# A change to a kernel

A Trainium2 kernel in raw Bass. Each change is traced through the code before it is run; then its result is given, and at the end why.

## The inputs

From the reference program:

~~~python
kernel_name = 'mk_prb_d2_jaxref_r8_89f004'
~~~

The reference program's inputs, by name, type and shape:

~~~text
L0_attn_x: float32 [2, 1024, 128]
L0_attn_bv_q: float32 [16, 8]
L0_attn_bv_k: float32 [16, 8]
L0_attn_bv_v: float32 [16, 8]
L0_ffn_gw: float32 [128, 32]
L0_ffn_gb: float32 [32]
L0_ffn_w1: float32 [32, 128, 64]
L0_ffn_b1: float32 [32, 64]
L0_ffn_w3: float32 [32, 128, 64]
L0_ffn_b3: float32 [32, 64]
L0_ffn_w2: float32 [32, 64, 128]
L0_ffn_b2: float32 [32, 128]
L0_ffn_sw1: float32 [128, 128]
L0_ffn_sb1: float32 [128]
L0_ffn_sw3: float32 [128, 128]
L0_ffn_sb3: float32 [128]
L0_ffn_sw2: float32 [128, 128]
L0_ffn_sb2: float32 [128]
L1_attn_pos_emb_k: float32 [256, 8]
L1_attn_Wq: float32 [128, 128]
L1_attn_Wk: float32 [128, 128]
L1_attn_Wv: float32 [128, 128]
L1_attn_Wproj: float32 [128, 128]
L1_ffn_gate_w: float32 [16, 128]
L1_ffn_gate_bias: float32 [16]
L1_ffn_gate_proj: float32 [16, 176, 128]
L1_ffn_up_proj: float32 [16, 176, 128]
L1_ffn_down_proj: float32 [16, 128, 176]
L1_ffn_shared_gate_w: float32 [352, 128]
L1_ffn_shared_up_w: float32 [352, 128]
L1_ffn_shared_down_w: float32 [128, 352]
~~~

## The kernel

This version passes the check below. Parts that the changes do not touch are left out, as marked.

~~~python
from contextlib import ExitStack
import concourse.bass as bass
from concourse import mybir
F32 = mybir.dt.float32
F32R = mybir.dt.float32r
BF16 = mybir.dt.bfloat16
U32 = mybir.dt.uint32
ALU = mybir.AluOpType
ACT = mybir.ActivationFunctionType
AX = mybir.AxisListType
P = 128
B, T, D = 2, 1024, 128
N = B * T
NT = N // P
H, HD = 16, 8
NB = T // P
CH = 512
NC = N // CH
EPS = 1e-5
TERMS = 3
RADIUS = 128
BAND = 3 * P
RELROW = 4 * P
C_ID, C_CAUSAL, C_IOTA, C_TRI8, C_TRI4, C_POW = 0, 128, 256, 288, 352, 368
C_ALL = 384
class Layer:
    def __init__(self, index, experts, group, top_groups, rows):
        self.index, self.E, self.per_group, self.top_groups = index, experts, group, top_groups
        self.G = experts // group
        self.rows = rows
        self.chunks = [min(P, rows - c) for c in range(0, rows, P)]
L0 = Layer(0, 32, 4, 4, 32 * 64 + 128)
L1 = Layer(1, 16, 4, 2, 16 * 176 + 352)
TOP = 4
LO_ROW = 64
def view(ap, *free):
    return bass.AP(ap.tensor, ap.offset, [ap.ap[0], *[list(f) for f in free]])
def f32(ap):
    return ap.bitcast(F32)
def flat(t):
    ap = t[:]
    return ap if len(ap.shape) == 2 else ap.rearrange("p a b -> p (a b)")
class Router:
    def __init__(self, nc, ctx, layer):
        def tile(name, shape, dt=F32):
            return ctx.enter_context(nc.sbuf_tensor(f"r{layer.index}_{name}", shape, dt))
        def sem(name):
            return ctx.enter_context(nc.semaphore(f"r{layer.index}_{name}"))
        self.layer = layer
        E, G = layer.E, layer.G
        self.sc, self.masked = tile("sc", [P, NT, E]), tile("masked", [P, NT, E])
        self.pair, self.gs = tile("pair", [P, 6, NT * G]), tile("gs", [P, NT, G])
# ... lines 53 to 59 left out
def choose(router, sb, dve, then, chosen):
    layer, k = router.layer, router.layer.index
    E, G, PG = layer.E, layer.G, layer.per_group
    sc, masked, pair, gs, cmp_a, cmp_b = router.sc, router.masked, router.pair, router.gs, router.cmp_a, router.cmp_b
# ... lines 64 to 110 left out
        ins = dve.max(top[:, t, :], masked[:, t, :])
# ... lines 112 to 114 left out
        ins = dve.max_index(topi[:, t, :], top[:, t, :], masked[:, t, :])
# ... lines 116 to 139 left out
def weights_turned(router, sb, pe, banks):
    E = router.layer.E
    pe.wait_ge(router.cw_ready, 1)
    for t in range(NT):
        ins = pe.transpose(banks[t // 4][0:E + 1, (t % 4) * P:(t % 4 + 1) * P], router.cw[:, t, :], sb["const"][:, C_ID:C_ID + P])
        if t % 4 == 3:
            ins.then_inc(router.cw_turned, 1)
def weights_hi(router, sb, act, banks):
    E = router.layer.E
    for c in range(NC):
        act.wait_ge(router.cw_turned, c + 1)
        if c == 0:
            act.wait_ge(router.cw_done, 1)
        act.activation(sb["cw_split"][0:E + 1, c * CH:(c + 1) * CH], banks[c][0:E + 1, :], ACT.Copy).then_inc(router.cw_hi_done, 1)
def weights_lo(router, sb, dve, banks):
    E = router.layer.E
    for c in range(NC):
        cols = slice(c * CH, (c + 1) * CH)
        dve.wait_ge(router.cw_hi_done, c + 1)
        dve.tensor_tensor(sb["cw_split"][LO_ROW:LO_ROW + E + 1, cols], banks[c][0:E + 1, :],
                          f32(sb["cw_split"][0:E + 1, cols]), ALU.subtract).then_inc(router.cw_done, 1)
def prepare(nc, d, sb, scr, router):
    layer = router.layer
    k = layer.index
    with ExitStack() as ctx:
        def tile(name, shape, dt=F32):
            return ctx.enter_context(nc.sbuf_tensor(f"{name}_{k}", shape, dt))
        def sem(name):
            return ctx.enter_context(nc.semaphore(f"{name}_{k}"))
        E, G, PG = layer.E, layer.G, layer.per_group
# ... lines 170 to 174 left out
        bank = [ctx.enter_context(nc.psum_tensor(f"bank{i}_{k}", [P, CH], F32)) for i in range(8)]
# ... lines 176 to 195 left out
        def _(sp):
# ... lines 197 to 210 left out
            else:
# ... lines 212 to 216 left out
                for name, hi, lo, order in (("q1", q_hi, q_lo, "hlh"), ("ka", k_hi[0], k_lo[0], "hhl"),
                                            ("kb", k_hi[1], k_lo[1], "hhl")):
                    sp.wait_ge(proj_used, NC if name == "q1" else 2 * NC)
                    for w, part in enumerate(order):
                        src = hi if part == "h" else lo
# ... lines 222 to 225 left out
        def _(pe):
            if k == 1:
# ... lines 228 to 231 left out
                pe.wait_ge(x_ready, NC)
            pe.wait_ge(x_loaded, 32) if k == 0 else None
            pe.wait_ge(xn_ready, 1)
            for t in range(NT):
# ... lines 236 to 249 left out
            if k == 1:
                pe.wait_ge(w_ready, 2)
                n = 0
                for w in range(2):
                    for c in range(NC):
# ... lines 255 to 258 left out
                        pe.matmul(out, w_lo[:, w, :], x_hi[:, cols], start=False, stop=False)
                        pe.matmul(out, w_hi[:, w, :], x_lo[:, cols], start=False, stop=True).then_inc(proj_ready, 1)
                        n += 1
                for t in range(NT):
                    if t % 4 == 0 and t >= 4:
                        pe.wait_ge(proj_used, 2 * NC + t // 4 - 1 if t >= 8 else 2 * NC)
                    out, cols = bank[(7, 5)[t // 4 % 2]][:, (t % 4) * P:(t % 4 + 1) * P], slice(t * P, (t + 1) * P)
                    pe.matmul(out, x_hi[:, cols], w_hi[:, 2, :], start=True, stop=False)
# ... lines 267 to 271 left out
        def _(act):
            for c in range(NC):
                act.wait_ge(turned, c + 1)
                act.activation(x_hi[:, c * CH:(c + 1) * CH], bank[c][:], ACT.Copy).then_inc(hi_ready, 1)
            act.wait_ge(exp_in, 1)
            act.activation(sc[:], sc[:], ACT.Exp if k == 0 else ACT.Sigmoid).then_inc(exp_ready, 1)
            if k == 1:
                for c in range(NC):
                    act.wait_ge(proj_ready, c + 1)
                    act.activation(q_hi[:, c * CH:(c + 1) * CH], bank[5 + c % 2][:], ACT.Copy).then_inc(proj_hi, 1)
        @block.gpsimd
        def _(pool):
            pool.memset(f32(sb["cw_split"][:]), 0.0).then_inc(router.cw_done, 1)
            pool.memset(cw[:, :, E:E + 1], 1.0).then_inc(router.cw_done, 1)
            if k == 0:
                pool.wait_ge(x_loaded, 32)
            pool.wait_ge(var_ready, 1)
            pool.tensor_tensor(stat[:, 3, :], stat[:, 2, :], sb["const"][:, C_POW:C_POW + NT], ALU.pow).then_inc(rstd_ready, 1)
        @block.vector
        def _(dve):
            count = [0]
            def then(ins):
                count[0] += 1
                ins.then_inc(step, 1)
                dve.wait_ge(step, count[0])
            def per_tile(ap):
                return view(ap, [1, NT], [0, D])
# ... lines 299 to 301 left out
            else:
                for c in range(NC):
                    dve.wait_ge(back, c + 1)
                    part = x[:, 4 * c:4 * c + 4, :]
                    dve.tensor_tensor(part, bank[c][:].rearrange("p (t d) -> p t d", d=D), part, ALU.add).then_inc(x_ready, 1)
                dve.wait_ge(x_ready, NC)
            then(dve.tensor_reduce(stat[:, 0, :], x[:], AX.X, ALU.add))
# ... lines 309 to 311 left out
            then(dve.tensor_reduce(stat[:, 0, :], sq[:], AX.X, ALU.add))
            dve.tensor_scalar(stat[:, 2, :], stat[:, 0, :], 1.0 / D, EPS, ALU.mult, ALU.add).then_inc(var_ready, 1)
            dve.wait_ge(loaded, 64)
            then(dve.tensor_copy(gw_hi[:], gw[:]))
# ... lines 316 to 375 left out
def sigmoid_attention(nc, d, sb, scr, router):
    SCALE = 4.0 * HD ** -0.5
    HALF, QUARTER = T // 2, T // 4
    PAIRS = B * H // 2
    K3 = TERMS * HD
    PER = 12
    SLOTS = PER * PAIRS
    KEPT = 12
    HELD, LAG = 9, 3
    with ExitStack() as ctx:
        def tile(name, shape, dt=F32):
            return ctx.enter_context(nc.sbuf_tensor("a0_" + name, shape, dt))
        def sem(name):
            return ctx.enter_context(nc.semaphore("a0_" + name))
# ... lines 390 to 393 left out
        duo = [ctx.enter_context(nc.psum_tensor(f"a0_duo{i}", [P, 2, HALF], F32)) for i in range(3)]
        acc = [ctx.enter_context(nc.psum_tensor(f"a0_acc{i}", [P, CH], F32)) for i in range(2)]
# ... lines 396 to 399 left out
        banks = [duo[c // 2][:, c % 2, :] for c in range(NC)]
        def wait(eng, s, value):
            if value > 0:
                eng.wait_ge(s, value)
        def rows(pair, hd):
            g = 2 * (pair % 2) + hd
            return slice(32 * g, 32 * g + K3)
        def home(pair):
            return pair // 2 % 2
        def place(n):
            pair, i = n // PER, n % PER
            return (pair, 1, i) if i < NB else (pair, 0, i - NB)
        def first_column(n):
            pair, x, kt = place(n)
            return max(kt * P - x * HALF, 0)
        def on_diagonal(n):
            pair, x, kt = place(n)
            return kt >= 4 * x
        def diagonals(n):
            return sum(on_diagonal(i) for i in range(n))
        def group(n):
            pair, x, kt = place(n)
            return 2 * pair + 1 - x
        def last_of(h):
            return PER * (h // 2) + (NB, PER)[h % 2]
        block = ctx.enter_context(nc.Block())
        @block.sync
        def _(sp):
            def load(pair, hd):
                sp.dma_start(f32(qs[rows(pair, hd), home(pair), :]), scr["q0h"][:, 2 * pair + hd]).then_inc(qk_loaded[pair % 4], 16)
                sp.dma_start(f32(ks[rows(pair, hd), home(pair), :]), scr["k0h"][:, 2 * pair + hd]).then_inc(qk_loaded[pair % 4], 16)
            def store(h, hd):
                pair, x = h // 2, 1 - h % 2
                for c in range(2):
                    at = x * HALF + c * QUARTER
                    sp.dma_start(scr["y0h"][2 * pair + hd, :, at:at + QUARTER],
                                 ys[32 * (2 * hd + c):32 * (2 * hd + c) + HD, h % 2, :]).then_inc(y_stored[h % 2], 16)
# ... lines 437 to 453 left out
        def _(pool):
            pool.memset(vs[:], 0.0).then_inc(cleared, 1)
            pool.wait_ge(cleared, 1)
            def copy_v(pair):
                if pair >= 2:
                    pool.wait_ge(pv_done, PER * (pair - 1))
                pool.tensor_copy(vs[:, pair % 2, :, :, 0:HD],
                                 sb["v"][:, 2 * pair * NB * HD:2 * (pair + 1) * NB * HD]
                                 .rearrange("p (h j d) -> p h j d", h=2, d=HD)).then_inc(v_ready, 1)
            copy_v(0)
            copy_v(1)
            for n in range(SLOTS):
                if n % PER == 6 and 2 <= n // PER + 1 < PAIRS:
                    copy_v(n // PER + 1)
                if on_diagonal(n):
                    lo = first_column(n)
                    pool.wait_ge(sig_done, n + 1)
                    part = probs[:, n % KEPT, :, lo:lo + P]
                    pool.tensor_tensor(part, part, view(sb["const"][:, C_CAUSAL:], [0, 2], [1, P]), ALU.mult).then_inc(masked, 1)
        @block.tensor
        def _(pe):
            def scores(n):
                pair, x, kt = place(n)
                lo = first_column(n)
                if n % PER == 0:
                    pe.wait_ge(qk_loaded[pair % 4], 64 * (pair // 4 + 1))
                wait(pe, sig_done, n - 2)
                for hd in range(2):
                    ins = pe.matmul(duo[n % 3][:, hd, lo:HALF], ks[rows(pair, hd), home(pair), kt * P:(kt + 1) * P],
                                    qs[rows(pair, hd), home(pair), x * HALF + lo:(x + 1) * HALF], start=True, stop=True)
                ins.then_inc(st_ready, 1)
            def values(n):
# ... lines 486 to 489 left out
                if kt == 0:
                    wait(pe, y_saved, h - 1)
                if on_diagonal(n):
                    pe.wait_ge(masked, diagonals(n + 1))
                else:
                    pe.wait_ge(sig_done, n + 1)
                for hd in range(2):
                    for c in range(2):
                        lo = max(kt * P - x * HALF - c * QUARTER, 0)
                        if lo < QUARTER:
                            to = 32 * (2 * hd + c)
                            ins = pe.matmul(acc[h % 2][to:to + 32, lo:QUARTER], vs[:, pair % 2, hd, kt, :],
                                            probs[:, n % KEPT, hd, c * QUARTER + lo:(c + 1) * QUARTER],
                                            start=(kt == 0), stop=(kt == 4 * x + 2 * c + 1))
                ins.then_inc(pv_done, 1)
            valued = 0
            for n in range(SLOTS + LAG):
                if n < SLOTS:
                    scores(n)
                if n >= HELD:
                    while valued <= n - LAG:
                        values(valued)
                        valued += 1
            pe.wait_ge(sig_done, SLOTS)
            weights_turned(router, sb, pe, banks)
        @block.scalar
        def _(act):
            for n in range(SLOTS):
                lo = first_column(n)
                act.wait_ge(st_ready, n + 1)
                wait(act, pv_done, n + 1 - KEPT)
                act.activation(probs[:, n % KEPT, :, lo:HALF], duo[n % 3][:, :, lo:HALF], ACT.Sigmoid, scale=SCALE).then_inc(sig_done, 1)
            weights_hi(router, sb, act, banks)
        @block.vector
        def _(dve):
            count = [0]
            def then(ins):
                count[0] += 1
                ins.then_inc(step, 1)
                dve.wait_ge(step, count[0])
            choosing = choose(router, sb, dve, then, router.sc)
            for h in range(2 * PAIRS):
                for _ in range(8):
                    next(choosing, None)
                dve.wait_ge(pv_done, last_of(h))
                wait(dve, y_stored[h % 2], 64 * (h // 2))
                dve.tensor_copy(ys[:, h % 2, :], acc[h % 2][:, 0:QUARTER]).then_inc(y_saved, 1)
            for _ in choosing:
                pass
            weights_lo(router, sb, dve, banks)
def softmax_attention(nc, d, sb, scr, router):
    SCALE = HD ** -0.5
    K3 = TERMS * HD
    MROW = K3
    PAIRS = B * H // 2
    HALF, QUARTER = T // 2, T // 4
    SLOTS = 16 * PAIRS
    LS = 14
    LR = LS + 12
    RING = 16
    KEYS = ((5, 0, 6, 1, 7, 2, 4, 3), (4, 0, 5, 1, 6, 2, 7, 3))
    with ExitStack() as ctx:
        def tile(name, shape, dt=F32):
            return ctx.enter_context(nc.sbuf_tensor("a1_" + name, shape, dt))
        def sem(name):
            return ctx.enter_context(nc.semaphore("a1_" + name))
        qs = tile("q", [P, 2, T], F32R)
        ka, kb = tile("ka", [P, 2, T], F32R), tile("kb", [P, 2, T], F32R)
        vs = tile("v", [P, 2, 2, NB, 32])
        probs = tile("probs", [P, 4, T])
        rel_sb = tile("rel", [P, 4, 2, BAND])
        rel_raw = tile("rel_raw", [P, RING, 2, BAND])
        part = tile("part", [P, 2, 2, 2, 4])
        negmax = tile("negmax", [P, 2, 2, 4])
        rows_sb = tile("rows", [8, 2, P], F32R)
        ys = tile("y", [P, 2, QUARTER])
        ident_r = tile("ident_r", [P, P], F32R)
        emb = tile("emb", [P, 3, BAND]); emb_hi = tile("emb_hi", [P, BAND], F32R); emb_all = tile("emb_all", [P, BAND], F32R)
        ecol = tile("ecol", [P, 4]); zeros = tile("zeros", [P, P])
        duo = [ctx.enter_context(nc.psum_tensor(f"a1_duo{i}", [P, T], F32)) for i in range(3)]
        rel_ps = ctx.enter_context(nc.psum_tensor("a1_rel_ps", [P, CH], F32))
        acc = ctx.enter_context(nc.psum_tensor("a1_acc_ps", [P, CH], F32))
        ident = sb["const"][:, C_ID:C_ID + P]
        max_rows = rel_ps[0:8, BAND:BAND + P]
        loaded, cleared, step, emb_ready, zeroed, ones_ready = (sem("loaded"), sem("cleared"), sem("step"), sem("emb_ready"),
                                                                sem("zeroed"), sem("ones_ready"))
        guarded = sem("guarded")
        qk_loaded = [sem(f"qk_loaded{s}") for s in range(4)]
        qk_reloaded = [sem(f"qk_reloaded{s}") for s in range(4)]
        rel_written = [sem(f"rel_written{s}") for s in range(4)]
        rel_read = [sem(f"rel_read{s}") for s in range(4)]
        row_stored = [sem(f"row_stored{s}") for s in range(2)]
        y_stored = [sem(f"y_stored{s}") for s in range(2)]
        rel_ready, saved_act, saved_dve = sem("rel_ready"), sem("saved_act"), sem("saved_dve")
        s_ready, part_ready, max_ready, row_ready, row_saved = (sem("s_ready"), sem("part_ready"), sem("max_ready"),
                                                                sem("row_ready"), sem("row_saved"))
        st_ready, exp_done, v_ready, pv_done, y_saved = sem("st_ready"), sem("exp_done"), sem("v_ready"), sem("pv_done"), sem("y_saved")
        def wait(eng, s, value):
            if value > 0:
                eng.wait_ge(s, value)
        def rows(pair, hd, count):
            g = 2 * (pair % 2) + hd
            return slice(32 * g, 32 * g + count)
        def home(pair):
            return pair // 2 % 2
        def on_act(r):
            return True
        def saved_before(r):
            return sum(on_act(x) for x in range(r)), sum(not on_act(x) for x in range(r))
        slots = range(-LR, SLOTS + 4)
        job_of = {}
        for n in slots:
            if 0 <= n + LS < SLOTS:
                job_of["s", n + LS] = len(job_of)
            if 0 <= n < SLOTS:
                job_of["t", n] = len(job_of)
        at_job = {v: k for k, v in job_of.items()}
        def bank_pair(kind, index):
            return duo[job_of[kind, index] % 3]
        banks = [duo[c // 2][:, c % 2 * CH:(c % 2 + 1) * CH] for c in range(NC)]
        block = ctx.enter_context(nc.Block())
        @block.sync
        def _(sp):
            sp.wait_ge(zeroed, 1)
            for g in range(4):
                sp.dma_start(emb[32 * g:32 * g + K3, 0, :], d["emb"]).then_inc(loaded, 16)
                sp.dma_start(ecol[32 * g:32 * g + K3, :], d["ecol24"]).then_inc(loaded, 16)
            sp.wait_ge(cleared, 1)
            sp.dma_start(scr["rel"][:, :, :, 0:P - 1].rearrange("s h p u -> p (s h) u"),
                         view(zeros[:], [0, 2 * RING], [1, P - 1])).then_inc(guarded, 16)
            sp.wait_ge(ones_ready, 2)
            def load(pair):
                for hd in range(2):
                    to = rows(pair, hd, K3)
                    for name, dst in (("q1h", qs), ("kah", ka), ("kbh", kb)):
                        sp.dma_start(f32(dst[to, home(pair), :]), scr[name][:, 2 * pair + hd]).then_inc(qk_loaded[pair % 4], 16)
            for n in slots:
                if n == -LR:
                    for pair in range(4):
                        load(pair)
                r = n + LR - 1
                if r > 0 and r % 2 == 1 and r < SLOTS:
                    e = r // 2
                    act_n, dve_n = saved_before(r + 1)
                    wait(sp, saved_act, act_n)
                    wait(sp, saved_dve, dve_n)
                    if e >= RING:
                        sp.wait_ge(rel_read[e % 4], 16 * ((e - RING) // 4 + 1))
                    if e == 0:
                        sp.wait_ge(guarded, 16)
                    sp.dma_start(scr["rel"][e % RING, :, :, P - 1:P - 1 + BAND].rearrange("h p u -> p h u"),
                                 rel_sb[:, e % 4, :, :]).then_inc(rel_written[e % 4], 16)
                r = n + LR - 3
                if r > 0 and r % 2 == 1 and r < SLOTS:
                    e = r // 2
                    sp.wait_ge(rel_written[e % 4], 16 * (e // 4 + 1))
                    wait(sp, rel_read[e % 4], 16 * (e // 4))
                    if e >= RING:
                        pair, j = (e - RING) // NB, (e - RING) % NB
                        last = max(KEYS[j // 4].index(kt) for kt in range(max(j - 1, 0), min(j + 2, NB)))
                        sp.wait_ge(st_ready, 16 * pair + j // 4 * 8 + last + 1)
                    row = scr["rel"][e % RING]
                    skewed = bass.AP(row.tensor, row.offset + P - 1, [[RELROW - 1, P], [P * RELROW, 2], [1, BAND]])
                    sp.dma_start(rel_raw[:, e % RING, :, :], skewed).then_inc(rel_read[e % 4], 16)
                m = n + LS - 3
                if m % 8 == 7 and 0 <= m < SLOTS:
                    h = m // 8
                    pair, x = h // 2, h % 2
                    sp.wait_ge(row_saved, h + 1)
                    for hd in range(2):
                        to = 32 * (2 * (pair % 2) + hd) + MROW
                        sp.dma_start(f32(qs[to:to + 1, home(pair), x * HALF:(x + 1) * HALF]),
                                     f32(rows_sb[4 * hd:4 * hd + 4, h % 2, :])).then_inc(row_stored[h % 2], 16)
            for s in range(2):
                sp.wait_ge(y_stored[s], 16 * 8 * PAIRS)
        @block.gpsimd
        def _(pool):
            pool.memset(emb[:], 0.0)
            pool.memset(ecol[:], 0.0).then_inc(zeroed, 1)
            pool.memset(zeros[:], 0.0).then_inc(cleared, 1)
            pool.memset(f32(ka[:]), 1.0).then_inc(ones_ready, 1)
            pool.memset(f32(kb[:]), 1.0).then_inc(ones_ready, 1)
            pool.memset(vs[:], 0.0).then_inc(cleared, 1)
            pool.wait_ge(cleared, 2)
            pool.memset(vs[:, :, :, :, HD:2 * HD], 1.0).then_inc(cleared, 1)
            pool.wait_ge(cleared, 3)
            def copy_v(pair):
                if pair >= 2:
                    pool.wait_ge(pv_done, 16 * (pair - 2) + 16)
                pool.tensor_copy(vs[:, pair % 2, :, :, 0:HD],
                                 sb["v"][:, 2 * pair * NB * HD:2 * (pair + 1) * NB * HD]
                                 .rearrange("p (h j d) -> p h j d", h=2, d=HD)).then_inc(v_ready, 1)
            def load(pair, hd, name, dst):
                pool.dma_start(f32(dst[rows(pair, hd, K3), home(pair), :]), scr[name][:, 2 * pair + hd]).then_inc(qk_reloaded[pair % 4], 16)
            def store(h):
                pair, x = h // 2, h % 2
                pool.wait_ge(y_saved, h + 1)
                for hd in range(2):
                    for c in range(2):
                        b, head = pair // (H // 2), 2 * pair % H + hd
                        at = x * HALF + c * QUARTER
                        for w in range(2):
                            pool.dma_start(scr["y1c"][w, b, head, :, at:at + QUARTER],
                                           ys[32 * (2 * hd + c) + HD * w:32 * (2 * hd + c) + HD * (w + 1), h % 2, :]).then_inc(y_stored[h % 2], 16)
            copy_v(0)
# ... lines 695 to 708 left out
        @block.tensor
        def _(pe):
            def free_pair(kind, index):
                before = at_job.get(job_of[kind, index] - 3)
                if before is not None:
                    pe.wait_ge(part_ready if before[0] == "s" else exp_done, before[1] + 1)
            def offsets(r):
                pair, j, hd = r // 16, r % 16 // 2, r % 2
                if r % 16 == 0:
                    if pair < 4:
                        pe.wait_ge(qk_loaded[pair], 96)
                    else:
                        pe.wait_ge(qk_reloaded[pair % 4], 96 * (pair // 4))
                act_n, dve_n = saved_before(r)
                wait(pe, *((saved_act, act_n) if on_act(r - 1) else (saved_dve, dve_n)))
                to = rows(pair, hd, K3)
                pe.matmul(rel_ps[:, 0:BAND], qs[to, home(pair), j * P:(j + 1) * P], emb_all[to, :],
                          start=True, stop=True).then_inc(rel_ready, 1)
            def has_band(j, x):
                return max(j - 1, 4 * x) < min(j + 2, 4 * x + 4)
            def scores(m):
                pair, j, x = m // 16, m % 16 // 2, m % 2
                out = bank_pair("s", m)
                edge = min(max(j + 2, 4 * x), 4 * x + 4)
                fresh = not has_band(j, x)
                if fresh:
                    free_pair("s", m)
                for kv, a, b in ((kb, edge, 4 * x + 4), (ka, 4 * x, edge)):
                    if a < b:
                        for hd in range(2):
                            to = rows(pair, hd, K3)
                            at = hd * CH - 4 * x * P
                            ins = pe.matmul(out[:, at + a * P:at + b * P], qs[to, home(pair), j * P:(j + 1) * P],
                                            kv[to, home(pair), a * P:b * P], start=fresh, stop=True, skip_group_check=not fresh)
                ins.then_inc(s_ready, 1)
            def scores_band(m):
                pair, j, x = m // 16, m % 16 // 2, m % 2
                if not has_band(j, x):
                    return
                a, b = max(j - 1, 4 * x), min(j + 2, 4 * x + 4)
                out, e = bank_pair("s", m), 8 * pair + j
                free_pair("s", m)
                pe.wait_ge(rel_read[e % 4], 16 * (e // 4 + 1))
                for hd in range(2):
                    at = hd * CH - 4 * x * P
                    pe.matmul(out[:, at + a * P:at + b * P], ident_r[:],
                              rel_raw[:, e % RING, hd, (a - j + 1) * P:(b - j + 1) * P].bitcast(F32R),
                              start=True, stop=True, skip_group_check=True)
            def turned(n):
                pair, x, kt = n // 16, n % 16 // 8, KEYS[n % 16 // 8][n % 8]
                out = bank_pair("t", n)
                edge = min(max(kt - 1, 4 * x), 4 * x + 4)
                for kv, a, b in ((kb, 4 * x, edge), (ka, edge, 4 * x + 4)):
                    if a < b:
                        for hd in range(2):
                            to = rows(pair, hd, K3 + 1)
                            at = hd * CH - 4 * x * P
                            ins = pe.matmul(out[:, at + a * P:at + b * P], kv[to, home(pair), kt * P:(kt + 1) * P],
                                            qs[to, home(pair), a * P:b * P], start=True, stop=True)
                return ins
            def turned_band(n):
                pair, x, kt = n // 16, n % 16 // 8, KEYS[n % 16 // 8][n % 8]
                out = bank_pair("t", n)
                ins = None
                for j in range(max(kt - 1, 4 * x), min(kt + 2, 4 * x + 4)):
                    for hd in range(2):
                        at = hd * CH + (j - 4 * x) * P
                        c = (kt - j + 1) * P
                        ins = pe.matmul(out[:, at:at + P], rel_raw[:, (8 * pair + j) % RING, hd, c:c + P], ident,
                                        is_transpose=True, start=False, stop=True, skip_group_check=True)
                return ins
            def values(n):
# ... lines 781 to 783 left out
                if n % 8 == 0:
                    wait(pe, y_saved, n // 8)
                pe.wait_ge(exp_done, n + 1)
                for hd in range(2):
                    for c in range(2):
                        to = 32 * (2 * hd + c)
                        at = hd * CH + c * QUARTER
                        ins = pe.matmul(acc[to:to + 32, 0:QUARTER], vs[:, pair % 2, hd, kt, :], probs[:, n % 4, at:at + QUARTER],
                                        start=(n % 8 == 0), stop=(n % 8 == NB - 1))
                ins.then_inc(pv_done, 1)
            pe.wait_ge(emb_ready, 2)
            for n in slots:
                m, r, h = n + LS, n + LR, (n + LS - 2) // 8
                if (m - 3) % 8 == 7 and 0 <= m - 3 < SLOTS:
                    pe.wait_ge(row_saved, (m - 3) // 8 + 1)
                if r < SLOTS:
                    offsets(r)
                if 0 <= m < SLOTS:
                    scores(m)
                if 0 <= n < SLOTS:
                    if n % 8 == 0:
                        pe.wait_ge(row_stored[n // 8 % 2], 32 * (n // 16 + 1))
                    free_pair("t", n)
                    t_last = turned(n)
                if 0 <= n < SLOTS:
                    (turned_band(n) or t_last).then_inc(st_ready, 1)
                if 0 <= m + 1 < SLOTS:
                    scores_band(m + 1)
                if (m - 2) % 8 == 7 and 0 <= m - 2 < SLOTS:
                    pe.wait_ge(max_ready, h + 1)
                    act_n, dve_n = saved_before(min(r + 1, SLOTS))
                    wait(pe, saved_act, act_n)
                    wait(pe, saved_dve, dve_n)
                    pe.transpose(max_rows, negmax[:, h % 2, :, :].rearrange("p a b -> p (a b)"), ident).then_inc(row_ready, 1)
                if 0 <= n - 2 < SLOTS:
                    values(n - 2)
            weights_turned(router, sb, pe, banks)
        @block.scalar
        def _(act):
            for n in slots:
                r = n + LR
                if r < SLOTS and on_act(r):
                    e = r // 2
                    act.wait_ge(rel_ready, r + 1)
                    wait(act, rel_written[e % 4], 16 * (e // 4))
                    act.activation(rel_sb[:, e % 4, r % 2, :], rel_ps[:, 0:BAND], ACT.Copy).then_inc(saved_act, 1)
                if 0 <= n < SLOTS:
                    act.wait_ge(st_ready, n + 1)
                    wait(act, pv_done, n - 3)
                    act.activation(probs[:, n % 4, :], bank_pair("t", n)[:], ACT.Exp, scale=SCALE).then_inc(exp_done, 1)
            weights_hi(router, sb, act, banks)
        @block.vector
        def _(dve):
            count = [0]
            def then(ins):
                count[0] += 1
                ins.then_inc(step, 1)
                dve.wait_ge(step, count[0])
            dve.tensor_copy(ident_r[:], ident).then_inc(emb_ready, 1)
            dve.wait_ge(loaded, 16 * 8)
            then(dve.tensor_scalar(emb[:, 1, :], emb[:, 0, :], ecol[:, 0:1], None, ALU.subtract))
            then(dve.tensor_copy(emb_hi[:], emb[:, 1, :]))
            then(dve.tensor_tensor(emb[:, 2, :], emb[:, 1, :], f32(emb_hi[:]), ALU.subtract))
            then(dve.tensor_scalar(emb[:, 2, :], emb[:, 2, :], ecol[:, 1:2], None, ALU.mult))
            dve.scalar_tensor_tensor(emb_all[:], f32(emb_hi[:]), ecol[:, 2:3], emb[:, 2, :], ALU.mult, ALU.add).then_inc(emb_ready, 1)
            choosing = choose(router, sb, dve, then, router.biased)
            for n in slots:
                m, r = n + LS, n + LR
                if (n - 3) % 8 == 7 and 0 <= n - 3 < SLOTS:
                    h = (n - 3) // 8
                    dve.wait_ge(pv_done, 8 * h + 8)
                    wait(dve, y_stored[h % 2], 128 * (h // 2))
                    dve.tensor_copy(ys[:, h % 2, :], acc[:, 0:QUARTER]).then_inc(y_saved, 1)
                if r < SLOTS and not on_act(r):
                    e = r // 2
                    dve.wait_ge(rel_ready, r + 1)
                    wait(dve, rel_written[e % 4], 16 * (e // 4))
                    dve.tensor_copy(rel_sb[:, e % 4, r % 2, :], rel_ps[:, 0:BAND]).then_inc(saved_dve, 1)
                if 0 <= m < SLOTS:
                    dve.wait_ge(s_ready, m + 1)
                    h, j, x = m // 8, m % 16 // 2, m % 2
                    dve.tensor_reduce(part[:, h % 2, x, :, j % 4], bank_pair("s", m)[:].rearrange("p (h t) -> p h t", h=2),
                                      AX.X, ALU.max, negate=True).then_inc(part_ready, 1)
                    if m % 8 == 7:
                        dve.wait_ge(part_ready, m + 1)
                        wait(dve, row_ready, h - 1)
                        dve.tensor_tensor(negmax[:, h % 2, :, :], part[:, h % 2, 0, :, :], part[:, h % 2, 1, :, :], ALU.min).then_inc(max_ready, 1)
                if (m - 2) % 8 == 7 and 0 <= m - 2 < SLOTS:
                    h = (m - 2) // 8
                    dve.wait_ge(row_ready, h + 1)
                    if h >= 2:
                        dve.wait_ge(row_stored[h % 2], 32 * (h // 2))
                    dve.tensor_copy(rows_sb[:, h % 2, :], max_rows).then_inc(row_saved, 1)
                if n >= 0 and n % 2 == 0:
                    next(choosing, None)
            for _ in choosing:
                pass
            weights_lo(router, sb, dve, banks)
def experts(nc, d, sb, scr, layer):
    k = layer.index
    E, CK = layer.E, layer.chunks
    K = len(CK)
    R = layer.rows
    with ExitStack() as ctx:
        def tile(name, shape, dt=F32):
            return ctx.enter_context(nc.sbuf_tensor(f"f{k}_{name}", shape, dt))
        def sem(name):
            return ctx.enter_context(nc.semaphore(f"f{k}_{name}"))
        GRP = 3
        starts = [0, 1, *range(3, K, GRP), K]
        groups = list(zip(starts, starts[1:]))
        raw = tile("raw", [P, 2, 4, GRP * P])
        wide = K * P
        w_hi = [tile(f"w{m}_hi", [P, wide], F32R) for m in (1, 3, 2)]
        w_lo = [tile(f"w{m}_lo", [P, wide], F32R) for m in (1, 3, 2)]
        sel = tile("sel", [P, wide], F32R)
        if k == 0:
            b1, b3 = tile("b1", [P, K]), tile("b3", [P, K])
            b2 = tile("b2", [P, D]); b2_hi = tile("b2_hi", [P, D], F32R); b2_lo = tile("b2_lo", [P, D], F32R)
        gate = tile("gate", [P, 2, CH]); up = tile("up", [P, 2, CH]); hid = tile("hid", [P, 2, CH])
        hid_hi = tile("hid_hi", [P, 4, CH], F32R); hid_lo = tile("hid_lo", [P, 4, CH], F32R)
        if k == 1:
            yv, ysum = sb["xn"], sb["v"]
            y_hi, y_lo = tile("y_hi", [P, N], F32R), tile("y_lo", [P, N], F32R)
            wp = tile("wp", [P, D]); wp_hi = tile("wp_hi", [P, D], F32R); wp_lo = tile("wp_lo", [P, D], F32R)
        else:
            yv = tile("yv", [P, N])
        yT = sb["yT"]
        def pb(name):
            return ctx.enter_context(nc.psum_tensor(f"f{k}_{name}", [P, CH], F32))
# ... lines 914 to 924 left out
        def pieces(m, c0, c1):
            if m != 2:
                return [(P, c0 * P, min(c1 * P, R))]
            full = R // P
            parts = [(P, c0 * P, min(c1, full) * P), (R - full * P, max(c0, full) * P, c1 * P)]
            return [p for p in parts if p[2] > p[1]]
        @block.sync
        def _(sp):
            if k == 0:
# ... lines 934 to 937 left out
                sp.dma_start(yv[:].rearrange("p (b t) -> p b t", b=B), scr["y0"]).then_inc(att_loaded, 16)
            else:
                sp.dma_start(wp[:], d["wproj"]).then_inc(small, 16)
            def load(n):
# ... lines 942 to 965 left out
        def raw_count(n):
            return sum(len(pieces(m, *groups[g])) for g in range(n % 2, n + 1, 2) for m in range(4))
        def split_hi(eng, n, copy):
            c0, c1 = groups[n]
            eng.wait_ge(raw_loaded[n % 2], 16 * raw_count(n))
            for m in range(4):
                for rows, a, b in pieces(m, c0, c1):
                    ins = copy((*w_hi, sel)[m][0:rows, a:b], raw[0:rows, n % 2, m, a - c0 * P:b - c0 * P])
            ins.then_inc(raw_hi, 1)
        def split_lo(eng, n):
            c0, c1 = groups[n]
            eng.wait_ge(raw_hi, n + 1)
            for m in range(3):
                for rows, a, b in pieces(m, c0, c1):
                    ins = eng.tensor_tensor(w_lo[m][0:rows, a:b], raw[0:rows, n % 2, m, a - c0 * P:b - c0 * P],
                                            f32(w_hi[m][0:rows, a:b]), ALU.subtract)
            ins.then_inc(raw_lo, 1)
        @block.tensor
        def _(pe):
            if k == 0:
                pe.wait_ge(bias_ready, 2)
            with pe.Fori(0, NC) as ti:
                cols = bass.ds(ti * CH, CH)
                def rise(c):
                    n, m = ti * K + c, CK[c]
                    ch = slice(c * P, c * P + m)
                    if c in starts:
                        pe.wait_ge(raw_lo, starts.index(c) + 1)
                    pe.wait_ge(gate_ready, ti * K + max(c - 1, 0) + 1)
                    g, u, w = g_ps[c % 2][0:m, :], u_ps[c % 2][0:m, :], c_ps[c % 2][0:m, :]
                    pe.matmul(g, w_hi[0][:, ch], sb["x_hi"][:, cols], start=True, stop=False)
                    pe.matmul(g, w_lo[0][:, ch], sb["x_hi"][:, cols], start=False, stop=False)
                    pe.matmul(g, w_hi[0][:, ch], sb["x_lo"][:, cols], start=False, stop=True).then_inc(g_ready, 1)
                    pe.wait_ge(hid_ready, ti * K + max(c - 1, 0) + 1)
                    pe.matmul(u, w_hi[1][:, ch], sb["x_hi"][:, cols], start=True, stop=False)
                    pe.matmul(u, w_lo[1][:, ch], sb["x_hi"][:, cols], start=False, stop=False)
                    pe.matmul(u, w_hi[1][:, ch], sb["x_lo"][:, cols], start=False, stop=True)
                    pe.matmul(w, sel[:, ch], sb["cw_split"][:, cols], start=True, stop=True).then_inc(u_ready, 1)
                def fall(c):
                    n, m = ti * K + c, CK[c]
# ... lines 1006 to 1037 left out
        def _(act):
            def split(n):
                split_hi(act, n, lambda o, x: act.activation(o, x, ACT.Copy))
            def token_tile(ti, first=False):
                for c in range(K + 1):
# ... lines 1043 to 1045 left out
                    if c < K:
                        m = CK[c]
                        act.wait_ge(g_ready, n + 1)
                        act.wait_ge(hid_ready, ti * K + max(c - 1, 0) + 1)
                        bias = {"bias": b1[0:m, c:c + 1]} if k == 0 else {}
                        act.activation(gate[0:m, c % 2, :], g_ps[c % 2][0:m, :], ACT.Silu, **bias).then_inc(gate_ready, 1)
                    if c >= 1:
                        c_ = c - 1
                        m = CK[c_]
                        act.wait_ge(hid_ready, ti * K + c_ + 2)
                        act.wait_ge(down_done, ti * K + max(c_ - 3, 0) + 1)
                        act.activation(hid_hi[0:m, c_ % 4, :], hid[0:m, c_ % 2, :], ACT.Copy).then_inc(hi_ready, 1)
            split(0)
# ... lines 1059 to 1067 left out
            def token_tile(ti, first=False):
                for c in range(K):
                    if first and c in starts[:-3]:
                        split_lo(pool, starts.index(c) + 2)
                    m = CK[c]
                    pool.wait_ge(hi_ready, ti * K + c + 1)
                    pool.tensor_tensor(hid_lo[0:m, c % 4, :], hid[0:m, c % 2, :], f32(hid_hi[0:m, c % 4, :]), ALU.subtract).then_inc(lo_ready, 1)
# ... lines 1075 to 1080 left out
        def _(dve):
            count = [0]
            def then(ins):
                count[0] += 1
                ins.then_inc(step, 1)
                dve.wait_ge(step, count[0])
# ... lines 1087 to 1101 left out
            with dve.Fori(0, NC) as ti:
# ... lines 1103 to 1108 left out
                for c in range(K):
# ... lines 1110 to 1113 left out
                    if k == 0:
                        dve.scalar_tensor_tensor(up[0:m, c % 2, :], u, b3[0:m, c:c + 1], g, ALU.add, ALU.mult).then_inc(up_ready, 1)
                    else:
                        dve.tensor_tensor(up[0:m, c % 2, :], u, g, ALU.mult).then_inc(up_ready, 1)
# ... lines 1118 to 1121 left out
                    if k == 1 and K - 6 <= c < K - 2:
# ... lines 1123 to 1125 left out
                        else:
                            dve.wait_ge(quotient_step, ti * 3 + at)
                        quotient[at]().then_inc(quotient_step if at < 3 else att_ready, 1)
                dve.wait_ge(down_done, ti * K + K + 1)
                if k == 0:
                    dve.tensor_tensor(yT[:, cols], y_ps[:], yv[:, cols], ALU.add).then_inc(y_ready, 1)
                else:
                    dve.tensor_copy(yT[:, cols], y_ps[:]).then_inc(y_ready, 1)
            if k == 1:
                for c in range(NC):
                    dve.wait_ge(turned, c + 1)
                    part = sb["x"][:, 4 * c:4 * c + 4, :]
                    bank = (z_ps, g_ps[0])[c % 2]
                    dve.tensor_tensor(part, bank[:].rearrange("p (t d) -> p t d", d=D), part, ALU.add).then_inc(out_ready, 1)
def two_layers(nc, d):
    with ExitStack() as ctx:
        def tile(name, shape, dt=F32):
            return ctx.enter_context(nc.sbuf_tensor(name, shape, dt))
# ... lines 1144 to 1152 left out
        for name in ("q0", "k0", "q1", "ka", "kb"):
            whole = nc.dram_tensor("scr_" + name, (TERMS, B, P, T), F32, kind="Internal").ap()
            scr[name] = whole.rearrange("w b p t -> w p b t")
            scr[name + "h"] = whole.rearrange("w b (h r) t -> w (b h) r t", r=HD)
        y0 = nc.dram_tensor("scr_y0", (B * H, HD, T), F32, kind="Internal").ap()
        scr["y0h"] = y0
        scr["y0"] = y0.rearrange("(b h) r t -> (h r) b t", b=B)
        y1c = nc.dram_tensor("scr_y1c", (2, B, H, HD, T), F32, kind="Internal").ap()
        scr["y1c"] = y1c
        scr["y1r"] = y1c.rearrange("w b h r t -> w (h r) b t")
        scr["rel"] = nc.dram_tensor("scr_rel", (16, 2, P, RELROW), F32, kind="Internal").ap()
# ... lines 1164 to 1173 left out
def selection(layer, np):
    sel = np.zeros((P, layer.rows), np.float32)
    per = 64 if layer.index == 0 else 176
    for r in range(layer.rows):
        e = min(r // per, layer.E)
        sel[e, r] = sel[LO_ROW + e, r] = 1.0
    return sel
def constants(np):
    c = np.zeros((P, C_ALL), np.float32)
    c[:, C_ID:C_ID + P] = np.eye(P)
    c[:, C_CAUSAL:C_CAUSAL + P] = np.triu(np.ones((P, P)))
    c[:, C_IOTA:C_IOTA + 32] = np.arange(32)
    c[:, C_TRI8:C_TRI8 + 64] = np.tril(np.ones((8, 8)), -1).ravel()
    c[:, C_TRI4:C_TRI4 + 16] = np.tril(np.ones((4, 4)), -1).ravel()
    c[:, C_POW:C_POW + NT] = -0.5
    return c
def laid_out(inputs, np):
# ... lines 1191 to 1194 left out
    rows24[:, 0] = np.tile(pos[RADIUS], TERMS)
    rows24[2 * HD:, 1] = 1.0
    rows24[:2 * HD, 2] = 1.0
    out = {
# ... lines 1199 to 1216 left out
        "ecol": np.stack([np.tile(pos[RADIUS], H), np.tile(pos[RADIUS - 1], H)], 1),
        "emb": np.tile(by_offset, (TERMS, 1)),
# ... lines 1219 to 1221 left out
def kernel(**inputs):
# ... lines 1223 to 1227 left out
    for name, a in laid_out(inputs, _np).items():
        arrays[f"in_{name}"] = a
        d[name] = nc.dram_tensor(f"in_{name}", a.shape, mybir.dt.from_np(a.dtype), kind="ExternalInput").ap()
    d["out"] = nc.dram_tensor("out_0", (N, D), F32, kind="ExternalOutput").ap()
# ... lines 1232 to 1235 left out
~~~

## The check

Each version is built for the chip and then run in the instruction-level simulator with its race detector on. The run must end, and the outputs must be finite and agree with the reference within bounds. A version can fail by a data race, a semaphore race, a deadlock, NaN or inf, wrong values, a read of memory that it has not written, or a refusal by the build. The simulator fills memory that was never written with NaN and refuses most reads of bytes that still belong to an earlier tile.

## Change 1, to the kernel above

~~~diff
--- before.py
+++ after.py
@@ -559,7 +559,8 @@
         probs = tile("probs", [P, 4, T])
         rel_sb = tile("rel", [P, 4, 2, BAND])
         rel_raw = tile("rel_raw", [P, RING, 2, BAND])
-        part = tile("part", [P, 2, 2, 2, 4])
+        part = tile("part", [P, 2, 4, 2, 4])
+        band_sum = tile("band_sum", [P, 2, 2, BAND])
         negmax = tile("negmax", [P, 2, 2, 4])
         rows_sb = tile("rows", [8, 2, P], F32R)
         ys = tile("y", [P, 2, QUARTER])
@@ -573,7 +574,7 @@
         max_rows = rel_ps[0:8, BAND:BAND + P]
         loaded, cleared, step, emb_ready, zeroed, ones_ready = (sem("loaded"), sem("cleared"), sem("step"), sem("emb_ready"),
                                                                 sem("zeroed"), sem("ones_ready"))
-        guarded = sem("guarded")
+        guarded, part_filled = sem("guarded"), sem("part_filled")
         qk_loaded = [sem(f"qk_loaded{s}") for s in range(4)]
         qk_reloaded = [sem(f"qk_reloaded{s}") for s in range(4)]
         rel_written = [sem(f"rel_written{s}") for s in range(4)]
@@ -606,6 +607,8 @@
         at_job = {v: k for k, v in job_of.items()}
         def bank_pair(kind, index):
             return duo[job_of[kind, index] % 3]
+        def band(j, x):
+            return max(j - 1, 4 * x), min(j + 2, 4 * x + 4)
         banks = [duo[c // 2][:, c % 2 * CH:(c % 2 + 1) * CH] for c in range(NC)]
         block = ctx.enter_context(nc.Block())
         @block.sync
@@ -670,6 +673,7 @@
             pool.memset(f32(ka[:]), 1.0).then_inc(ones_ready, 1)
             pool.memset(f32(kb[:]), 1.0).then_inc(ones_ready, 1)
             pool.memset(vs[:], 0.0).then_inc(cleared, 1)
+            pool.memset(part[:], 3.0e38).then_inc(part_filled, 1)
             pool.wait_ge(cleared, 2)
             pool.memset(vs[:, :, :, :, HD:2 * HD], 1.0).then_inc(cleared, 1)
             pool.wait_ge(cleared, 3)
@@ -724,36 +728,19 @@
                 to = rows(pair, hd, K3)
                 pe.matmul(rel_ps[:, 0:BAND], qs[to, home(pair), j * P:(j + 1) * P], emb_all[to, :],
                           start=True, stop=True).then_inc(rel_ready, 1)
-            def has_band(j, x):
-                return max(j - 1, 4 * x) < min(j + 2, 4 * x + 4)
             def scores(m):
                 pair, j, x = m // 16, m % 16 // 2, m % 2
                 out = bank_pair("s", m)
                 edge = min(max(j + 2, 4 * x), 4 * x + 4)
-                fresh = not has_band(j, x)
-                if fresh:
-                    free_pair("s", m)
+                free_pair("s", m)
                 for kv, a, b in ((kb, edge, 4 * x + 4), (ka, 4 * x, edge)):
                     if a < b:
                         for hd in range(2):
                             to = rows(pair, hd, K3)
                             at = hd * CH - 4 * x * P
                             ins = pe.matmul(out[:, at + a * P:at + b * P], qs[to, home(pair), j * P:(j + 1) * P],
-                                            kv[to, home(pair), a * P:b * P], start=fresh, stop=True, skip_group_check=not fresh)
+                                            kv[to, home(pair), a * P:b * P], start=True, stop=True)
                 ins.then_inc(s_ready, 1)
-            def scores_band(m):
-                pair, j, x = m // 16, m % 16 // 2, m % 2
-                if not has_band(j, x):
-                    return
-                a, b = max(j - 1, 4 * x), min(j + 2, 4 * x + 4)
-                out, e = bank_pair("s", m), 8 * pair + j
-                free_pair("s", m)
-                pe.wait_ge(rel_read[e % 4], 16 * (e // 4 + 1))
-                for hd in range(2):
-                    at = hd * CH - 4 * x * P
-                    pe.matmul(out[:, at + a * P:at + b * P], ident_r[:],
-                              rel_raw[:, e % RING, hd, (a - j + 1) * P:(b - j + 1) * P].bitcast(F32R),
-                              start=True, stop=True, skip_group_check=True)
             def turned(n):
                 pair, x, kt = n // 16, n % 16 // 8, KEYS[n % 16 // 8][n % 8]
                 out = bank_pair("t", n)
@@ -807,8 +794,6 @@
                     t_last = turned(n)
                 if 0 <= n < SLOTS:
                     (turned_band(n) or t_last).then_inc(st_ready, 1)
-                if 0 <= m + 1 < SLOTS:
-                    scores_band(m + 1)
                 if (m - 2) % 8 == 7 and 0 <= m - 2 < SLOTS:
                     pe.wait_ge(max_ready, h + 1)
                     act_n, dve_n = saved_before(min(r + 1, SLOTS))
@@ -847,6 +832,7 @@
             then(dve.tensor_scalar(emb[:, 2, :], emb[:, 2, :], ecol[:, 1:2], None, ALU.mult))
             dve.scalar_tensor_tensor(emb_all[:], f32(emb_hi[:]), ecol[:, 2:3], emb[:, 2, :], ALU.mult, ALU.add).then_inc(emb_ready, 1)
             choosing = choose(router, sb, dve, then, router.biased)
+            dve.wait_ge(part_filled, 1)
             for n in slots:
                 m, r = n + LS, n + LR
                 if (n - 3) % 8 == 7 and 0 <= n - 3 < SLOTS:
@@ -861,13 +847,30 @@
                     dve.tensor_copy(rel_sb[:, e % 4, r % 2, :], rel_ps[:, 0:BAND]).then_inc(saved_dve, 1)
                 if 0 <= m < SLOTS:
                     dve.wait_ge(s_ready, m + 1)
-                    h, j, x = m // 8, m % 16 // 2, m % 2
-                    dve.tensor_reduce(part[:, h % 2, x, :, j % 4], bank_pair("s", m)[:].rearrange("p (h t) -> p h t", h=2),
-                                      AX.X, ALU.max, negate=True).then_inc(part_ready, 1)
+                    h, j, x, e = m // 8, m % 16 // 2, m % 2, m // 2
+                    a, b = band(j, x)
+                    both = bank_pair("s", m)[:].rearrange("p (h t) -> p h t", h=2)
+                    if a < b:
+                        wait(dve, part_ready, m - 1)
+                        dve.wait_ge(rel_read[e % 4], 16 * (e // 4 + 1))
+                        kind = 3 if x == 1 and j <= 4 else 2
+                        for hd in range(2):
+                            wide = (b - a) * P
+                            ins = dve.tensor_tensor_reduce(band_sum[:, m % 2, hd, 0:wide], both[:, hd, (a - 4 * x) * P:(b - 4 * x) * P],
+                                                     rel_raw[:, e % RING, hd, (a - j + 1) * P:(b - j + 1) * P], -1.0, 3.0e38,
+                                                     ALU.add, ALU.min, part[:, h % 2, kind, hd, j % 4:j % 4 + 1])
+                        lo, hi = ((b, 4 * x + 4) if a == 4 * x else (4 * x, a))
+                        lo, hi = lo - 4 * x, hi - 4 * x
+                    else:
+                        lo, hi = 0, 4
+                    ins = dve.tensor_reduce(part[:, h % 2, x, :, j % 4], both[:, :, lo * P:hi * P],
+                                            AX.X, ALU.max, negate=True)
+                    ins.then_inc(part_ready, 1)
                     if m % 8 == 7:
                         dve.wait_ge(part_ready, m + 1)
                         wait(dve, row_ready, h - 1)
-                        dve.tensor_tensor(negmax[:, h % 2, :, :], part[:, h % 2, 0, :, :], part[:, h % 2, 1, :, :], ALU.min).then_inc(max_ready, 1)
+                        dve.tensor_reduce(negmax[:, h % 2, :, :].rearrange("p a b -> p (a b)"),
+                                          part[:, h % 2, :, :, :].rearrange("p k a b -> p (a b) k"), AX.X, ALU.min).then_inc(max_ready, 1)
                 if (m - 2) % 8 == 7 and 0 <= m - 2 < SLOTS:
                     h = (m - 2) // 8
                     dve.wait_ge(row_ready, h + 1)
~~~

### Trace

1. Hunks in order.
- Tiles: `part` grows from [P,2,2,2,4] to [P,2,4,2,4]; `band_sum` [P,2,2,BAND] is new.
- Semaphores: `part_filled` is new.
- Helper: `band(j, x)` gives the band's key-tile range.
- Pool: `memset(part[:], 3.0e38)` increments `part_filled`.
- PE: `scores` always calls `free_pair` and uses `start=True`. `scores_band`, its `rel_read` wait and its call are removed.
- DVE start: a wait on `part_filled`.
- DVE scores: two `tensor_tensor_reduce` for a band, a `tensor_reduce` over the remaining columns, and a four-way minimum into `negmax`.

2. Space. `band_sum` adds 2·2·384·4 = 6144 bytes per partition and `part` adds 128. The tiles named in `softmax_attention` come to about 118,480 bytes before and 124,752 after. The printed tiles of `experts` for k=1 (K=25, `wide`=3200) give seven wide tiles of 12,800 bytes, `raw` 12,288, gate/up/hid/hid_hi/hid_lo 28,672, y_hi/y_lo 16,384 and the wp tiles 1,536: 148,480. Both functions receive the same `sb`, and the larger one fits already. Space closes.

3. Which columns does each DVE instruction cover? For x=0, the bands are j=0 (0,2), 1 (0,3), 2 (1,4), 3 (2,4), 4 (3,4). The rest, by `lo, hi`, is (2,4), (3,4), (0,1), (0,2), (0,3). For x=1, j=3 gives (4,5), rest (1,4); j=4 (4,6), rest (2,4); j=5 (4,7), rest (3,4); j=6 (5,8), rest (0,1); j=7 (6,8), rest (0,2). No remainder is empty and no band has columns left on both sides. Without a band (x=0, j≥5; x=1, j≤2), `lo, hi = 0, 4` covers all.

4. Does each cell of `part` get the right value? Kinds 0 and 1 are written for every j. Kind 2 is written by x=0 for j=0..4, and by x=1 for j=5..7. Kind 3 is written only by x=1 at j=3 (h even, column 3) and j=4 (h odd, column 0). Every other kind 3 cell keeps 3.0e38 from Pool, below the fp32 limit and neutral for `ALU.min`. No cell is written by both halves: j=3 and j=4 take kind 2 for x=0 and kind 3 for x=1. Old values of pair−1 cannot survive, because the same cells are rewritten for each pair.

5. Sign. Read by its argument order, the instruction forms score plus rel, multiplies by −1.0 and takes the minimum from 3.0e38. That gives minus the band's maximum, matching `negate=True` in the other reduction. The Trainium skill does not give this instruction's operand order, so some doubt stays on the builder's side. Its operands are one PSUM fp32 tensor, one SBUF fp32 tensor and SBUF outputs. The skill's PSUM page permits only one PSUM tensor input for VectorE, and this has one. Shapes match: `wide` is (b−a)·128 on all three, at most 384.

6. The final minimum. `part[:, h % 2]` as "p (a b) k" is [P,8,4] with steps 1 and 8; reduction over X leaves [P,8], equal to the flattened `negmax` slot. Head and tile order are preserved, so the transpose into `max_rows` reads the same layout.

7. Is the memset ordered before use? Every DVE write to `part` follows `dve.wait_ge(part_filled, 1)`. Pool reaches the memset before any wait of its own, so this cannot stall DVE. `band_sum` is only written.

8. Same-engine hazards. At m, `wait(dve, part_ready, m - 1)` proves operations through m−2 done, exactly the previous user of `band_sum[:, m % 2]`. For m=0 and 1 none is needed. Before the final minimum, `part_ready >= m + 1` covers m. Its increment sits on the last reduction, after both band instructions; VectorE is a strict FIFO per the Trainium skill's PSUM page, and this is an increment on completion of a later datapath instruction, not a sequencer instruction. The accumulator outputs therefore precede the minimum.

9. The removed PE wait on `rel_read`: does `turned_band` still see loaded `rel_raw`? DVE now waits `rel_read[e % 4] >= 16 * (e // 4 + 1)` before the band of m, then increments `part_ready`. In the steady state `free_pair("t", n)` looks back three jobs to s(n+13), needing `part_ready >= n + 14`. At n=0 that covers m=13, while j=0..3 need band m no later than 6. At n=16p+8, it covers m=16p+21, while j=7 first has its band at 16p+15. `turned` is called after that wait.

10. The tail of step 9. With S=SLOTS, t(S−14) looks back at t(S−16), not at an s job. It is in x=0 and needs only j≤3, covered earlier by s(S−2). t(S−13) looks back at s(S−1), so all x=1 slots from S−8 are covered. The lost wait closes by transitivity.

11. May SP overwrite `rel_raw` while DVE reads it? For e≥16 SP waits `st_ready` at the last turned user of e−16. For j=3 that is n=16p+7, whose `free_pair` covers m=16p+20, against the DVE reads at 16p+6 and 16p+7. For j=0, the last of keys 0 and 1 in KEYS[0] is index 3, covering m=16p+16 against reads at 16p and 16p+1. For j=7, KEYS[1] puts key 7 at index 6 and key 6 at 4: n=16p+14 covers 16p+27 against 16p+15. Ordered.

12. Can the semaphore be met by another DMA? SP waits `rel_read[e % 4]` for 16·(e//4) before the next increment on that semaphore, so one transfer at a time counts. `part_ready` still rises once per m.

13. Deadlock. SP issues rel_raw for e at slot 2e−22 and DVE needs it from slot 2e−14. For e=16+8p+j, SP's dependency is at most t(16p+7) or t(16p+15), before DVE's need at 16p+18+2j, or one slot later for j≥5, where only x=1 has a band. For j=7 that is 16p+33. SP's `row_saved` wait at slot n concerns DVE's slot n−1, so at slot 2e−22 it still precedes the need. PE's `free_pair("s", m)` has only moved later, after nothing that depends on m itself. No cycle appears.

14. PSUM. Bank pairs hold separate heads in separate banks. In `scores` the kb write then ka write start groups on disjoint columns; the second start clears bits, not data, and nothing accumulates afterwards. DVE finishes all reads of the pair before `part_ready`, which the third following job awaits. `turned_band` adds into columns last started by ka, as the band starts at `edge`; the clear by the kb start comes before that ka start.

15. Left-out code: `load` and the Pool loop are partly unseen. The printed pieces remove no `s_ready`, `st_ready` or `part_ready` increment they could wait for. The change of the maximum's rounding (fp32 add instead of an F32R matmul) affects only the subtracted stabiliser, common to numerator and denominator.

16. Weighing. No fault is found. The riskiest access is PE's `turned_band` read of `rel_raw`, closed by DVE's `rel_read` wait followed by `pe.wait_ge(part_ready ...)` in `free_pair`. The remaining doubt is the build's acceptance and meaning of `tensor_tensor_reduce`. The forecast is a pass.

Verdict before the run: it passes the check (chance of passing: 77 in 100).

### Result

The version passed the check. It also gave the right result on a Trainium2 chip.

## Why change 1 passed

A near version failed with a data race:

~~~text
RaceCondition: Single-core race (core 0)
WRITE(a1_band_sum) without proper synchronization with prior op WRITE(a1_band_sum) which is DVE instruction #323, but this WRITE is only synchronized with DVE instructions through #322.
[cut]
~~~

From that version to this one:

~~~diff
--- before.py
+++ after.py
@@ -561,5 +561,5 @@
         rel_raw = tile("rel_raw", [P, RING, 2, BAND])
         part = tile("part", [P, 2, 4, 2, 4])
-        band_sum = tile("band_sum", [P, 2, BAND])
+        band_sum = tile("band_sum", [P, 2, 2, BAND])
         negmax = tile("negmax", [P, 2, 2, 4])
         rows_sb = tile("rows", [8, 2, P], F32R)
@@ -852,9 +852,10 @@
                     both = bank_pair("s", m)[:].rearrange("p (h t) -> p h t", h=2)
                     if a < b:
+                        wait(dve, part_ready, m - 1)
                         dve.wait_ge(rel_read[e % 4], 16 * (e // 4 + 1))
                         kind = 3 if x == 1 and j <= 4 else 2
                         for hd in range(2):
                             wide = (b - a) * P
-                            ins = dve.tensor_tensor_reduce(band_sum[:, hd, 0:wide], both[:, hd, (a - 4 * x) * P:(b - 4 * x) * P],
+                            ins = dve.tensor_tensor_reduce(band_sum[:, m % 2, hd, 0:wide], both[:, hd, (a - 4 * x) * P:(b - 4 * x) * P],
                                                      rel_raw[:, e % RING, hd, (a - j + 1) * P:(b - j + 1) * P], -1.0, 3.0e38,
                                                      ALU.add, ALU.min, part[:, h % 2, kind, hd, j % 4:j % 4 + 1])
~~~

The easiest place to break is `band_sum`, a scratch output that no printed line reads. The checker still orders its writes. In the near version `band_sum[:, hd, 0:wide]` was rewritten by every banded m, and the band branch held no wait on DVE's own earlier work. The message reports a `WRITE(a1_band_sum)` against DVE instruction #323 while synchronized only "through #322". The two m values are not named; likely they are neighbouring banded ones.

This version selects `m % 2` and adds `wait(dve, part_ready, m - 1)`. One increment is made per m, so the value m−1 proves operations through m−2 complete, and m−2 is the latest that can have used the same slot. The increment is on the closing `tensor_reduce`, behind both band instructions. The deciding rule comes from the message: two DVE writes to the same bytes need between them a wait that covers the earlier one, or an explicit drain. The two slots without the wait, or the wait without them, were not run.

The removed `scores_band` also took PE's `rel_read` wait away. DVE now makes that wait before it increments `part_ready`, and `free_pair("t", n)` waits on `part_ready` before `turned_band` reads `rel_raw`; for the last slots that look back at a t job it waits on `exp_done` instead, and an earlier slot's `part_ready` wait covers them.

The trace in hindsight. The forecast was right. Step 8 decided it, with steps 9 and 10 for the removed wait. Step 8's "exactly the previous user" is false: at m=16, m=14 has no band and the last user of slot 0 is m=8, still covered. Step 9's "At n=0 that covers m=13" is false: no t(−1) job exists, so three jobs back is s(12). That slot has kt=5 and reads no band, and n=1 covers m=14. Step 11's "reads at 16p and 16p+1" is false: j=0 with x=1 has no band, so only 16p. Step 5 rested on a guess at `tensor_tensor_reduce`; the build, the simulator and the chip run settle that it is accepted and gives right values here.

To carry over. When a change adds a scratch output rewritten on each trip of one engine, check that a completion wait covers the last write to that slot, even if nothing reads it. When a removed block held a wait, find the chain that now carries it, including the first and last trips.
